# Moving the low-part subtraction of the three-way query/key split from the Vector engine to GpSimd, with a four-slot remainder buffer

A Trainium2 kernel in raw Bass, reviewed for correctness before it was run.

## The reference

~~~python
import numpy as np
import jax
import jax.numpy as jnp
def _softmax(x, axis=-1):
    return jax.nn.softmax(x, axis=axis)
def _gelu(x):
    return jax.nn.gelu(x, approximate=True)
def _silu(x):
    return jax.nn.silu(x)
def _sigmoid(x):
    return jax.nn.sigmoid(x)
def _layernorm(x, axis=-1, eps=1e-05):
    m = jnp.mean(x, axis=axis, keepdims=True)
    v = jnp.var(x, axis=axis, keepdims=True)
    return (x - m) / jnp.sqrt(v + eps)
def _scatter_add(tgt, idx, src, axis=0):
    return tgt.at[idx].add(src)
def _segment_sum(src, seg, n):
    return jax.ops.segment_sum(src, seg, n)
kernel_name = 'mk_flamingo_gated_d2_seqx_r4_e16a57'
def setup_inputs(seed: int=0):
    np.random.seed(seed)
    _w = jnp.asarray
    def _rec_inputs():
        import jax
        import jax.numpy as jnp
        _rk = jax.random.key(seed)
        x = -0.0005207 + 1.001 * jax.random.normal(jax.random.fold_in(_rk, 1), (4, 1024, 256), jnp.float32)
        _lenS = 1024 - jax.random.randint(jax.random.fold_in(_rk, 7), (4,), 0, max(1, 1024 // 4) + 1, jnp.int32)
        _lenS2 = 64 - jax.random.randint(jax.random.fold_in(_rk, 8), (4,), 0, max(1, 64 // 4) + 1, jnp.int32)
        _ctx_1024P = jax.random.normal(jax.random.fold_in(_rk, 11), (4, 16, 256), jnp.float32)
        _ctx_1024c = jax.random.dirichlet(jax.random.fold_in(_rk, 511), 0.3 * jnp.ones((16,), jnp.float32), (4, 64))
        _ctx_1024t = jnp.einsum('bsk,bkd->bsd', _ctx_1024c, _ctx_1024P)
        _ctx_1024t = _ctx_1024t * jax.lax.rsqrt(jnp.mean(jnp.square(_ctx_1024t)) + 1e-12) * 0.953939
        ctx_1024 = 2.81802e-05 + 1.00001 * (_ctx_1024t + 0.3 * jax.random.normal(jax.random.fold_in(_rk, 611), (4, 64, 256), jnp.float32))
        _validS = jnp.arange(1024)[None, :] < _lenS[:, None]
        _validS2 = jnp.arange(64)[None, :] < _lenS2[:, None]
        _causal = jnp.tril(jnp.ones((1024, 1024), dtype=bool))
        mask_Bx1x1xS2_bf1 = jnp.ones((4, 1, 1, 64), dtype=bool)
        _g = jax.random.normal(jax.random.fold_in(_rk, 9001), (2, 2), jnp.float32)
        _g = jnp.sign(_g) * jnp.maximum(jnp.abs(_g), 1.0) + (_g == 0) * 1.0
        g_xattn = _g[0]
        g_ffn = _g[1]
        return (x, ctx_1024, mask_Bx1x1xS2_bf1, g_xattn, g_ffn)
    x, ctx_1024, mask_Bx1x1xS2_bf1, g_xattn, g_ffn = _rec_inputs()
    def _L0_xattn_setup():
        import jax, jax.numpy as jnp
        import numpy as np
        D_MODEL = 256
        N_HEADS = 16
        D_HEAD = D_MODEL // N_HEADS
        def _split_heads(x):
            B, L, D = x.shape
            return x.reshape(B, L, N_HEADS, D_HEAD).transpose(0, 2, 1, 3)
        key = jax.random.key(seed)
        ks = jax.random.split(key, 6)
        B, LQ, LK = (4, 128, 1024)
        scale = 1.0 / np.sqrt(D_MODEL)
        return {'q_in': jax.random.normal(ks[0], (B, LQ, D_MODEL), dtype=jnp.float32), 'mem': jax.random.normal(ks[1], (B, LK, D_MODEL), dtype=jnp.float32), 'mem_mask': jnp.ones((B, 1, 1, LK), dtype=bool), 'Wq': jax.random.normal(ks[2], (D_MODEL, D_MODEL), dtype=jnp.float32) * scale, 'Wk': jax.random.normal(ks[3], (D_MODEL, D_MODEL), dtype=jnp.float32) * scale, 'Wv': jax.random.normal(ks[4], (D_MODEL, D_MODEL), dtype=jnp.float32) * scale, 'Wo': jax.random.normal(ks[5], (D_MODEL, D_MODEL), dtype=jnp.float32) * scale}
    _L0_xattn_all = _L0_xattn_setup()
    _L0_xattn_in = {k: v for k, v in _L0_xattn_all.items() if k in ('Wq', 'Wk', 'Wv', 'Wo')}
    del _L0_xattn_all
    def _L0_ffn_setup():
        import jax, jax.numpy as jnp
        import numpy as np
        from jax import lax
        DIM = 256
        INTER = 128
        N_EXPERTS = 16
        TOPK = 4
        ROUTE_SCALE = 2.5
        VOCAB = 8000
        def _silu_and_mul(gu):
            gate, up = jnp.split(gu, 2, axis=-1)
            return jax.nn.silu(gate) * up
        key = jax.random.key(seed)
        ks = jax.random.split(key, 8)
        x = jax.random.normal(ks[0], (2, 128, DIM), dtype=jnp.float32)
        input_ids = jax.random.randint(ks[1], (2, 128), 0, VOCAB)
        s = 0.02
        gate_w = jax.random.normal(ks[2], (N_EXPERTS, DIM), dtype=jnp.float32) * s
        gate_b = jax.random.normal(ks[3], (N_EXPERTS,), dtype=jnp.float32) * s
        w13 = jax.random.normal(ks[4], (N_EXPERTS, 2 * INTER, DIM), dtype=jnp.float32) * s
        w2 = jax.random.normal(ks[5], (N_EXPERTS, DIM, INTER), dtype=jnp.float32) * s
        w13_s = jax.random.normal(ks[6], (2 * INTER, DIM), dtype=jnp.float32) * s
        w2_s = jax.random.normal(ks[7], (DIM, INTER), dtype=jnp.float32) * s
        return {'x': x, 'input_ids': input_ids, 'gate_w': gate_w, 'gate_b': gate_b, 'w13': w13, 'w2': w2, 'w13_s': w13_s, 'w2_s': w2_s}
    _L0_ffn_all = _L0_ffn_setup()
    _L0_ffn_in = {k: v for k, v in _L0_ffn_all.items() if k in ('input_ids', 'gate_w', 'gate_b', 'w13', 'w2', 'w13_s', 'w2_s')}
    del _L0_ffn_all
    def _L1_xattn_setup():
        import jax, jax.numpy as jnp
        import numpy as np
        HEADS = 16
        key = jax.random.key(seed)
        ks = jax.random.split(key, 6)
        b, n, m, dim = (2, 512, 128, 256)
        s = dim ** (-0.5)
        return {'x': jax.random.normal(ks[0], (b, n, dim), jnp.float32), 'mem': jax.random.normal(ks[1], (b, m, dim), jnp.float32), 'Wq': jax.random.normal(ks[2], (dim, dim), jnp.float32) * s, 'Wkv': jax.random.normal(ks[3], (dim, 2 * dim), jnp.float32) * s, 'Wout': jax.random.normal(ks[4], (dim, dim), jnp.float32) * s, 'bout': jnp.zeros((dim,), jnp.float32)}
    _L1_xattn_all = _L1_xattn_setup()
    _L1_xattn_in = {k: v for k, v in _L1_xattn_all.items() if k in ('Wq', 'Wkv', 'Wout', 'bout')}
    del _L1_xattn_all
    def _L1_ffn_setup():
        import jax, jax.numpy as jnp
        import numpy as np
        LN_EPS = 0.001
        EPS = 1e-05
        QB = 128.0
        def ste_round(x):
            return x + jax.lax.stop_gradient(jnp.round(x) - x)
        key = jax.random.key(seed)
        k1, k2 = jax.random.split(key)
        x = jax.random.normal(k1, (4, 2048, 256), dtype=jnp.float32)
        weight = jax.random.normal(k2, (256, 256), dtype=jnp.float32) * 0.02
        ln_gamma = jnp.ones((256,), dtype=jnp.float32)
        ln_beta = jnp.zeros((256,), dtype=jnp.float32)
        return {'x': x, 'weight': weight, 'ln_gamma': ln_gamma, 'ln_beta': ln_beta}
    _L1_ffn_all = _L1_ffn_setup()
    _L1_ffn_in = {k: v for k, v in _L1_ffn_all.items() if k in ('weight', 'ln_gamma', 'ln_beta')}
    del _L1_ffn_all
    return {'x': x, 'ctx_1024': ctx_1024, 'mask_Bx1x1xS2_bf1': mask_Bx1x1xS2_bf1, 'g_xattn': g_xattn, 'g_ffn': g_ffn, 'L0_xattn_Wq': _L0_xattn_in['Wq'], 'L0_xattn_Wk': _L0_xattn_in['Wk'], 'L0_xattn_Wv': _L0_xattn_in['Wv'], 'L0_xattn_Wo': _L0_xattn_in['Wo'], 'L0_ffn_input_ids': _L0_ffn_in['input_ids'], 'L0_ffn_gate_w': _L0_ffn_in['gate_w'], 'L0_ffn_gate_b': _L0_ffn_in['gate_b'], 'L0_ffn_w13': _L0_ffn_in['w13'], 'L0_ffn_w2': _L0_ffn_in['w2'], 'L0_ffn_w13_s': _L0_ffn_in['w13_s'], 'L0_ffn_w2_s': _L0_ffn_in['w2_s'], 'L1_xattn_Wq': _L1_xattn_in['Wq'], 'L1_xattn_Wkv': _L1_xattn_in['Wkv'], 'L1_xattn_Wout': _L1_xattn_in['Wout'], 'L1_xattn_bout': _L1_xattn_in['bout'], 'L1_ffn_weight': _L1_ffn_in['weight'], 'L1_ffn_ln_gamma': _L1_ffn_in['ln_gamma'], 'L1_ffn_ln_beta': _L1_ffn_in['ln_beta']}
def reference(x, ctx_1024, mask_Bx1x1xS2_bf1, g_xattn, g_ffn, L0_xattn_Wq, L0_xattn_Wk, L0_xattn_Wv, L0_xattn_Wo, L0_ffn_input_ids, L0_ffn_gate_w, L0_ffn_gate_b, L0_ffn_w13, L0_ffn_w2, L0_ffn_w13_s, L0_ffn_w2_s, L1_xattn_Wq, L1_xattn_Wkv, L1_xattn_Wout, L1_xattn_bout, L1_ffn_weight, L1_ffn_ln_gamma, L1_ffn_ln_beta):
    import jax
    import jax.numpy as jnp
    def _L0_xattn_ref(q_in, mem, mem_mask, Wq, Wk, Wv, Wo):
        import jax, jax.numpy as jnp
        import numpy as np
        D_MODEL = 256
        N_HEADS = 16
        D_HEAD = D_MODEL // N_HEADS
        def _split_heads(x):
            B, L, D = x.shape
            return x.reshape(B, L, N_HEADS, D_HEAD).transpose(0, 2, 1, 3)
        q = _split_heads(q_in @ Wq.T)
        k = _split_heads(mem @ Wk.T)
        v = _split_heads(mem @ Wv.T)
        scores = jnp.einsum('bhqd,bhkd->bhqk', q, k) / jnp.sqrt(jnp.float32(D_HEAD))
        scores = jnp.where(mem_mask, scores, -jnp.inf)
        attn = jax.nn.softmax(scores, axis=-1)
        out = jnp.einsum('bhqk,bhkd->bhqd', attn, v)
        B, H, LQ, Dh = out.shape
        out = out.transpose(0, 2, 1, 3).reshape(B, LQ, H * Dh)
        return out @ Wo.T
    def _L0_ffn_ref(x, input_ids, gate_w, gate_b, w13, w2, w13_s, w2_s):
        import jax, jax.numpy as jnp
        import numpy as np
        from jax import lax
        DIM = 256
        INTER = 128
        N_EXPERTS = 16
        TOPK = 4
        ROUTE_SCALE = 2.5
        VOCAB = 8000
        def _silu_and_mul(gu):
            gate, up = jnp.split(gu, 2, axis=-1)
            return jax.nn.silu(gate) * up
        B, S, D = x.shape
        xt = x.reshape(-1, D)
        T = xt.shape[0]
        scores = jax.nn.sigmoid(xt.astype(jnp.float32) @ gate_w.T)
        biased = scores + gate_b
        _, idx = lax.top_k(biased, TOPK)
        w = jnp.take_along_axis(scores, idx, axis=-1)
        w = w / jnp.sum(w, axis=-1, keepdims=True)
        w = w * ROUTE_SCALE
        comb = jnp.zeros((T, N_EXPERTS), jnp.float32)
        comb = comb.at[jnp.arange(T)[:, None], idx].add(w)
        comb = comb.astype(x.dtype)
        def expert_body(y, args):
            w13_e, w2_e, c_e = args
            h = _silu_and_mul(xt @ w13_e.T)
            return (y + c_e[:, None] * (h @ w2_e.T), None)
        y, _ = lax.scan(expert_body, jnp.zeros_like(xt), (w13, w2, comb.T))
        y = y + _silu_and_mul(xt @ w13_s.T) @ w2_s.T
        return y.astype(x.dtype).reshape(B, S, D)
    def _L1_xattn_ref(x, mem, Wq, Wkv, Wout, bout):
        import jax, jax.numpy as jnp
        import numpy as np
        HEADS = 16
        b, n, dim = x.shape
        h = HEADS
        d = dim // h
        scale = d ** (-0.5)
        mem_len = mem.shape[1]
        q = x @ Wq
        xc = jnp.concatenate((mem, x), axis=1)
        kv = xc @ Wkv
        k, v = jnp.split(kv, 2, axis=-1)
        def to_heads(t):
            bb, nn, _ = t.shape
            return t.reshape(bb, nn, h, d).transpose(0, 2, 1, 3)
        q, k, v = (to_heads(q), to_heads(k), to_heads(v))
        dots = jnp.einsum('bhid,bhjd->bhij', q, k) * scale
        j = dots.shape[-1]
        i_idx = jnp.arange(n)[:, None]
        j_idx = jnp.arange(j)[None, :]
        mask = j_idx > i_idx + mem_len
        dots = jnp.where(mask[None, None], -jnp.inf, dots)
        attn = jax.nn.softmax(dots, axis=-1)
        out = jnp.einsum('bhij,bhjd->bhid', attn, v)
        out = out.transpose(0, 2, 1, 3).reshape(b, n, dim)
        return out @ Wout + bout
    def _L1_ffn_ref(x, weight, ln_gamma, ln_beta):
        import jax, jax.numpy as jnp
        import numpy as np
        LN_EPS = 0.001
        EPS = 1e-05
        QB = 128.0
        def ste_round(x):
            return x + jax.lax.stop_gradient(jnp.round(x) - x)
        mu = jnp.mean(x, axis=-1, keepdims=True)
        var = jnp.var(x, axis=-1, keepdims=True)
        xn = (x - mu) * jax.lax.rsqrt(var + LN_EPS) * ln_gamma + ln_beta
        beta = jnp.mean(jnp.abs(weight))
        w_q = jnp.clip(ste_round(weight / (beta + EPS)), -1.0, 1.0)
        gamma = jnp.max(jnp.abs(xn))
        xq = jnp.clip(xn * QB / gamma, -QB + EPS, QB - EPS)
        y = jnp.einsum('bsd,du->bsu', xq, w_q)
        return y * (gamma * beta / QB)
    x = x + jnp.tanh(g_xattn[0]) * _L0_xattn_ref(_layernorm(x, axis=-1), ctx_1024, mask_Bx1x1xS2_bf1, L0_xattn_Wq, L0_xattn_Wk, L0_xattn_Wv, L0_xattn_Wo)
    x = x + jnp.tanh(g_ffn[0]) * _L0_ffn_ref(_layernorm(x, axis=-1), L0_ffn_input_ids, L0_ffn_gate_w, L0_ffn_gate_b, L0_ffn_w13, L0_ffn_w2, L0_ffn_w13_s, L0_ffn_w2_s)
    x = x + jnp.tanh(g_xattn[1]) * _L1_xattn_ref(_layernorm(x, axis=-1), ctx_1024, L1_xattn_Wq, L1_xattn_Wkv, L1_xattn_Wout, L1_xattn_bout)
    x = x + jnp.tanh(g_ffn[1]) * _L1_ffn_ref(_layernorm(x, axis=-1), L1_ffn_weight, L1_ffn_ln_gamma, L1_ffn_ln_beta)
    return x
_drawn_inputs = setup_inputs
def setup_inputs(seed=0):
    import zlib
    import numpy as np
    out = dict(_drawn_inputs(seed))
    spreads = {'g_ffn': (-1.0, 0.6),
     'L1_xattn_bout': (0.0, 0.427),
     'L1_ffn_ln_gamma': (1.0, 0.6),
     'L1_ffn_ln_beta': (0.0, 1.973)}
    factors = {'L0_ffn_gate_w': 6.674,
     'L0_ffn_gate_b': 8.0,
     'L0_ffn_w13': 5.67,
     'L0_ffn_w2': 5.664,
     'L0_ffn_w13_s': 7.104,
     'L0_ffn_w2_s': 7.136}
    for name, (base, spread) in spreads.items():
        noise = np.random.default_rng([zlib.crc32(name.encode()), seed]).standard_normal(out[name].shape)
        drawn = base * np.exp(spread * noise) if base else spread * noise
        out[name] = jnp.asarray(drawn.astype(out[name].dtype))
    for name, factor in factors.items():
        out[name] = (out[name] * factor).astype(out[name].dtype)
    return out
~~~

## The kernel before

This version passed the check below.

Parts that the change does not touch are left out, as marked.

~~~python
from contextlib import ExitStack
import concourse.bass as bass
from concourse import mybir
import numpy as np
ACT = mybir.ActivationFunctionType
ALU = mybir.AluOpType
AX = mybir.AxisListType
F32, F16, BF16 = mybir.dt.float32, mybir.dt.float16, mybir.dt.bfloat16
U8, U32 = mybir.dt.uint8, mybir.dt.uint32
RADD = bass.bass_isa.ReduceOp.add
RMAX = bass.bass_isa.ReduceOp.max
P = 128
B, L, D = 4, 1024, 256
CTX = 64
H, DH = 16, 16
KH = D // P
NT = B * L // P
CH = 512
TC = CH // P
E = 16
NE = E + 1
INTER = 128
TOPK = 4
ROUTE_SCALE = 2.5
WS = 64.0
G = 4
NG = H // G
UNITS = B * NG
KEYS = CTX + L
KT = (KEYS + P - 1) // P
PARTS = 3
STACK = 6 * DH
Q_SLOTS = (0, 0, 0, 1, 1, 2)
K_SLOTS = (0, 1, 2, 0, 1, 0)
BIG = 1.0e30
SCALE = DH ** -0.5
QB = 128.0
QEPS = 1e-5
ROUND = 12582912.0
CREDIT = 4
RING = 4
class Ring:
# ... lines 43 to 57 left out
    def free(self, c, name):
# ... lines 59 to 63 left out
        return e, c * self.by.count(e) + self.moved_before[e] - self.previous[at:].count(e) + 1
def hold(eng, sem, n, tick):
    eng.wait_ge(sem, n)
    eng.sem_inc(tick, 1)
class Order:
    def __init__(self, eng, sem, base):
        self.eng, self.sem, self.base, self.n = eng, sem, base, 0
    def mark(self, ins):
        self.n += 1
        ins.then_inc(self.sem, 1)
    def wait(self):
        self.eng.wait_ge(self.sem, self.base + self.n)
    def hold(self, tick):
        hold(self.eng, self.sem, self.base + self.n, tick)
def flamingo(nc, x, ctxT, mask, g_xattn, g_ffn, wqT0, wkT0, wvT0, woT0, gwT, gb, w13T, w2T, w13sT, w2sT,
             wq1, wkv1, wout1, bout1, wf, gamma1, beta1, out):
    q_parts = nc.dram_tensor("q_parts", [B, KH, 2, PARTS, G * DH, L], BF16, kind="Internal").ap()
    k_parts = nc.dram_tensor("k_parts", [B, KH, 2, PARTS, G * DH, KEYS], BF16, kind="Internal").ap()
    v_parts = nc.dram_tensor("v_parts", [UNITS, P, KT * G * 32], F32, kind="Internal").ap()
    with ExitStack() as ctx:
        def sb(name, shape, dt):
            return ctx.enter_context(nc.sbuf_tensor(name, shape, dt))
        ps = ctx.enter_context(nc.psum_tensor("ps", [P, 8, 512], F32))
# ... lines 87 to 111 left out
        s_tick = ctx.enter_context(nc.semaphore("tick"))
# ... lines 113 to 127 left out
        LN_MARKS = 2
        def ln_vector(eng, order, c, eps, s_var, s_rstd, s_xn, free=None, dst=xn):
            for j in range(TC):
                ins = eng.bn_stats(stats[:, j, :], tile_of(c * TC + j))
# ... lines 132 to 135 left out
            order.mark(ins)
            order.wait()
            eng.tensor_scalar(ve[:], mv[:, :, 1], eps, None, ALU.add).then_inc(s_var, 1)
            eng.wait_ge(s_rstd, c + 1)
            if free:
                eng.wait_ge(*free)
            for j in range(TC):
                eng.tensor_scalar(dst[:, j, :], tile_of(c * TC + j), mv[:, j, 0:1], rstd[:, j:j + 1],
                                  ALU.subtract, ALU.mult).then_inc(s_xn, 1)
        def ln_pool(eng, c, s_var, s_rstd):
            eng.wait_ge(s_var, c + 1)
            eng.tensor_tensor(rstd[:], ve[:], half[:], ALU.pow).then_inc(s_rstd, 1)
        class Pe:
            def __init__(self, eng, ring, sems):
                self.eng, self.ring = eng, ring
                self.full_sem, self.moved_sems = sems[0], {"act": sems[1], "dve": sems[2]}
# ... lines 152 to 161 left out
            def transpose_chunk(self, c, names, s_xn):
                for kh, name in enumerate(names):
# ... lines 164 to 169 left out
                    self.full(ins)
        def credit(ins, sem, n=1):
            ins.then_inc(sem, n)
        reset(region1, region2, small)
# ... lines 174 to 193 left out
        STAGES = 4
        stage = view(region0, "stage", [P, STAGES + 1, 3 * D], F32)
        probs = (prob, view(region0, "prob_odd", [P, TC, H * CTX], F32))
        with ExitStack() as sc:
            def sem(name):
                return sc.enter_context(nc.semaphore("p_" + name))
# ... lines 200 to 225 left out
            @block.gpsimd
            def _(pool):
                nc.gpsimd.memset(ident[:], 0.0).then_inc(s_pself, 1)
                nc.gpsimd.memset(identb[:], 0.0).then_inc(s_pself, 1)
# ... lines 230 to 232 left out
                nc.gpsimd.memset(half[:], -0.5).then_inc(s_pself, 1)
                pool.wait_ge(s_pself, 5)
                for m in (ident, identb):
                    nc.gpsimd.affine_select(out=m[:], in_=m[:], compare_op=ALU.not_equal, fill=1.0, base=0,
                                            pattern=[[-1, P]], channel_multiplier=1)
                nc.gpsimd.affine_select(out=bd[:], in_=bd[:], compare_op=ALU.is_ge, fill=0.0, base=0,
                                        pattern=[[-DH, 8]], channel_multiplier=1).then_inc(s_pself, 1)
                pool.wait_ge(s_pself, 6)
                nc.gpsimd.affine_select(out=bd[:], in_=bd[:], compare_op=ALU.is_ge, fill=0.0, base=DH - 1,
                                        pattern=[[DH, 8]], channel_multiplier=-1).then_inc(s_const, 1)
# ... lines 243 to 258 left out
            def _(dve):
# ... lines 260 to 265 left out
                order.mark(nc.vector.tensor_scalar(mneg[0:1, :], mrow[0:1, :], -1.0, 3.0e38, ALU.add, ALU.mult))
                order.wait()
                order.mark(nc.vector.tensor_scalar(mneg[0:1, :], mneg[0:1, :], 10.0, None, ALU.mult))
                order.wait()
                for j in range(8):
                    nc.vector.tensor_copy(maskb[0:1, :, j * CTX:(j + 1) * CTX],
                                          mneg[0:1, :].rearrange("p (b k) -> p b k", b=B))
                dve.wait_ge(s_kT, KH)
                order.mark(nc.vector.tensor_copy(kT_sb[:], ps[:, 0:KH, 0:B * CTX]))
                order.wait()
                dve.wait_ge(s_const, 1)
                for m in range(KH):
# ... lines 278 to 304 left out
        with ExitStack() as sc:
            def sem(name):
                return sc.enter_context(nc.semaphore("a_" + name))
            queries = [("x0", "act"), ("x1", "act"), ("q0", "act"), ("q1", "act")]
            rest = [(f"pt{a}", "act") for a in range(8)] + [("oT0", "act"), ("oT1", "act"), ("o0", "dve"), ("o1", "dve")]
            CHUNKS, OF_ACT, OF_DVE = 2 * B, 14, 2
# ... lines 311 to 322 left out
            SHARED = (0, STAGES, 1)
# ... lines 324 to 346 left out
            @block.gpsimd
            def _(pool):
                def normalise(c, h):
                    for j in range(TC):
                        pool.wait_ge(s_rsum, c * TC + j + 1)
                        pr = probs[h][:, j, :].rearrange("p (h k) -> p h k", k=CTX)
                        nc.gpsimd.tensor_tensor(pr, pr, rsum[:, j, :].unsqueeze(2).to_broadcast([P, H, CTX]),
                                                ALU.mult).then_inc(s_prob, 1)
                def body(c, h, b, b_next, more):
                    if h == 0:
                        pool.wait_ge(s_act, c * OF_ACT + 4 + CREDIT)
                        nc.gpsimd.tensor_copy(vcur[:], vbd[:, bass.ds(b, 1), :].rearrange("p a n -> p (a n)")).then_inc(s_vcur, 1)
                    if more:
# ... lines 360 to 369 left out
                for part in range(PARTS):
                    pool.wait_ge(s_const, 3 + part)
                    nc.gpsimd.affine_select(out=selE[:], in_=selE[:], compare_op=ALU.not_equal, fill=1.0, base=-E * part,
                                            pattern=[[-1, E], [0, P]], channel_multiplier=1).then_inc(s_const, 1)
# ... lines 374 to 376 left out
            def _(act):
# ... lines 378 to 382 left out
                def move(rg, c, name, dst):
                    act.wait_ge(s_full, rg.full(c, name))
                    nc.scalar.activation(dst, ps[:, rg.bank(name), :], ACT.Copy).then_inc(s_act, 1)
                def move_queries(rg, c):
                    for k in range(KH):
# ... lines 388 to 420 left out
            def _(dve):
                credit(nc.vector.memset(junk[:, 2:3], 0.0), s_dve, CREDIT)
                credit(nc.vector.memset(junk[:, 3:4], 0.0), s_shift, 2)
                credit(nc.vector.memset(junk[:, 0:1], 0.0), s_staged, STAGES)
                def low(k, signal=True):
                    at_ = k[1]
                    dve.wait_ge(s_high, k[0] + 1)
# ... lines 428 to 433 left out
                def shift(c, h, j, order):
# ... lines 435 to 437 left out
                    order.mark(nc.vector.tensor_reduce(nmx[:, j, :], s3, AX.X, ALU.max, negate=True))
                    order.wait()
                    nc.vector.tensor_tensor(probs[h][:, j, :].rearrange("p (h k) -> p h k", k=CTX), s3,
                                            nmx[:, j, :].unsqueeze(2).to_broadcast([P, H, CTX]),
                                            ALU.add).then_inc(s_shift, 1)
                def row_sum(c, h, j, order):
                    dve.wait_ge(s_exp, c * TC + j + 1)
                    order.mark(nc.vector.tensor_reduce(sums[:, j, :], probs[h][:, j, :].rearrange("p (h k) -> p h k", k=CTX),
                                                       AX.X, ALU.add))
                    order.wait()
                    nc.vector.reciprocal(rsum[:, j, :], sums[:, j, :]).then_inc(s_rsum, 1)
                def add(rg, period, c):
# ... lines 450 to 460 left out
                FIRST, EACH = 2 * LN_MARKS + 2 * TC, LN_MARKS + 2 * TC
# ... lines 462 to 587 left out
        CB = 2
# ... lines 589 to 591 left out
        with ExitStack() as sc:
            def sem(name):
                return sc.enter_context(nc.semaphore("e_" + name))
# ... lines 595 to 600 left out
            FRONT, CHOOSE = 15, 7
            block = sc.enter_context(nc.Block())
            CHUNKS = 2 * B
            PER = NE // TC
# ... lines 605 to 614 left out
            @block.gpsimd
            def _(pool):
                with pool.Fori(0, NT) as f:
                    pool.wait_ge(s_var, f + 1)
                    nc.gpsimd.tensor_tensor(rstd[:, 0:1], ve[:, 0:1], half[:, 0:1], ALU.pow).then_inc(s_rstd, 1)
                    pool.wait_ge(s_nlg, f + 1)
                    nc.gpsimd.tensor_tensor(eg[:], euler[:], nlg[:], ALU.pow).then_inc(s_exp, 1)
            @block.scalar
# ... lines 623 to 651 left out
            def _(dve):
# ... lines 653 to 656 left out
                nc.vector.scalar_tensor_tensor(out=gwl[:], in0=gw_sb[:], scalar=WS, in1=gwh[:], op0=ALU.mult,
                                               op1=ALU.subtract).then_inc(s_gw, 1)
                def norm(f):
                    order = Order(dve, s_norm, f * 2)
                    order.mark(nc.vector.bn_stats(stats[:, 0, :], tile_of(f)))
                    order.hold(s_tick)
                    order.mark(nc.vector.bn_aggr(mv[:, 0, :], stats[:, 0, :]))
                    order.wait()
                    nc.vector.tensor_scalar(ve[:, 0:1], mv[:, 0, 1:2], 1e-5, None, ALU.add).then_inc(s_var, 1)
                    dve.wait_ge(s_rstd, f + 1)
                    nc.vector.tensor_scalar(xn[:, 0, :], tile_of(f), mv[:, 0, 0:1], rstd[:, 0:1],
                                            ALU.subtract, ALU.mult).then_inc(s_xn, 1)
                def low(f):
                    dve.wait_ge(s_xh, f + 1)
                    nc.vector.tensor_tensor(xl[:, :, slot(f)], xT_ps, xh[:, :, slot(f)], ALU.subtract).then_inc(s_xl, 1)
                def negate(f):
                    dve.wait_ge(s_lg, f + 1)
                    nc.vector.tensor_scalar(nlg[:], lg_ps, -1.0 / WS, None, ALU.mult).then_inc(s_nlg, 1)
                def choose(f):
                    order = Order(dve, s_front, f * FRONT)
                    def step(ins):
                        order.mark(ins)
                        order.wait()
                    dve.wait_ge(s_exp, f + 1)
                    step(nc.vector.tensor_scalar(e1[:], eg[:], 1.0, None, ALU.add))
# ... lines 682 to 691 left out
                def weigh(f):
                    order = Order(dve, s_front, f * FRONT + CHOOSE)
                    def step(ins):
                        order.mark(ins)
                        order.wait()
                    step(nc.vector.tensor_reduce(chosen[:], eq[:].rearrange("p r e -> p e r"), AX.X, ALU.add))
                    step(nc.vector.tensor_tensor(comb[:], chosen[:], sg[:], ALU.mult))
# ... lines 699 to 704 left out
                    nc.vector.tensor_tensor(cparts[:, 2 * E:3 * E], crest[:], cparts[:, E:2 * E],
                                            ALU.subtract).then_inc(s_cp, 1)
                    assert order.n + CHOOSE == FRONT, order.n
                def hidden(c, k, par):
# ... lines 709 to 715 left out
                    order.mark(nc.vector.scalar_tensor_tensor(out=h_buf[:, par, :], in0=ps[:, 5 + 2 * par, :],
                                                              scalar=1.0 / WS, in1=t, op0=ALU.mult, op1=ALU.mult))
                    order.wait()
                    order.mark(nc.vector.tensor_copy(hh[:, par, :], h_buf[:, par, :]))
                    order.wait()
                    nc.vector.tensor_tensor(hl[:, par, :], h_buf[:, par, :], hh[:, par, :], ALU.subtract).then_inc(s_h, 1)
                def tile(f, begins, finishes):
                    if begins:
# ... lines 724 to 744 left out
            def _(pe):
# ... lines 746 to 762 left out
                def gate_up(c, k, par):
# ... lines 764 to 777 left out
                    ins.then_inc(s_gu, 1)
                def down(c, k, par, last=False):
                    pe.wait_ge(s_h, c * NE + k + 1)
                    for j in range(TC):
# ... lines 782 to 786 left out
                                                   skip_group_check=True)
                    return ins
                def tile(f, begins, finishes):
                    if begins:
                        transposes(f)
                    if finishes:
                        pe.wait_ge(s_cT, f)
                        comb_transposed(f - 1, ct_early)
                    if begins:
                        logits(f)
                def chunk(c, route):
                    pe.wait_ge(s_cT, (c + 1) * TC + 1)
                    gate_up(c, 0, 0)
                    pe.wait_ge(s_yread, c + 1)
                    for a in range(2):
                        nc.tensor.matmul(ps[:, a, :], onesb[:], zeros[:], start=True, stop=False, skip_group_check=True)
                    with pe.Fori(0, TC) as t:
                        f, k = (c + 1) * TC + t, PER * t + 1
                        for i in range(PER):
                            gate_up(c, k + i, (1 + i) % 2)
                            if i == 1 and route:
                                logits(f)
                            down(c, k + i - 1, i % 2)
                            if i == 0 and route:
                                pe.wait_ge(s_cT, f + 1)
                                transposes(f)
                            if i == PER - 1 and route:
                                comb_transposed(f)
                    down(c, E, 0, last=True).then_inc(s_y, 1)
                chunks(pe, tile, chunk)
        reset(region1, region2, small)
        at["region0"] = 0
        qp = view(region0, "qp", [P, 2 * PARTS, KH, L], BF16)
        kp = view(region1, "kp", [P, 2 * PARTS, KH, KEYS], BF16)
        vs = view(region1, "vs", [P, KT, H, 32], F32)
        xch = view(region1, "xch", [P, KH, KEYS], F16)
        xcl = view(region1, "xcl", [P, KH, KEYS], F16)
        wout_sb = view(region2, "wout", [P, KH, D], F32)
        region2_base = at["region2"]
        w_sb = view(region2, "w", [P, KH, 3 * D], F32)
        wh = view(region2, "wh", [P, KH, 3 * D], F16)
        wl = view(region2, "wl", [P, KH, 3 * D], F16)
        c_sb = view(region2, "c", [P, KH, B * CTX], F32)
        ch = view(region2, "ch", [P, KH, B * CTX], F16)
        cl = view(region2, "cl", [P, KH, B * CTX], F16)
        rest = view(small, "rest", [P, 2, CH], F32)
        xn_halves = (xn, view(small, "xn_half1", [P, TC, D], F32))
        junk = view(small, "junk", [P, 4], F32)
        KCH = ((0, CH), (CH, CH), (2 * CH, CTX))
        VT = ((0, 2), (2, 2), (4, 2), (6, 1), (7, 1), (8, 1))
        with ExitStack() as sc:
            def sem(name):
                return sc.enter_context(nc.semaphore("r_" + name))
            QN = [f"q{m}{h}" for h in range(2) for m in range(KH)]
            KN = [f"k{m}{n}" for n in range(3) for m in range(KH)]
            ring = Ring([(f"x{k}{h}", "dve") for h in range(2) for k in range(KH)] + [(n, "dve") for n in QN + KN] +
                        [(f"v{n}", "act") for n in range(len(VT))])
            N_ACT, N_SPLIT = len(VT), len(QN + KN)
            s_full, s_act, s_dve = sem("bank_full"), sem("act_moved"), sem("dve_moved")
            s_var, s_rstd, s_xn = sem("var"), sem("rstd"), sem("xn")
            s_in, s_ctx, s_const, s_self = sem("in"), sem("ctx"), sem("const"), sem("self")
            s_high, s_parts, s_pstored, s_vstored = sem("high"), sem("parts"), sem("parts_stored"), sem("values_stored")
            s_whigh, s_wsplit, s_xhigh = sem("weights_high"), sem("weights_split"), sem("x_high")
            SELF = 2 * LN_MARKS + N_SPLIT
            P_STORES, V_STORES = 2 * 2 * PARTS * 16, NG * 16
            def part_of(name, b, part, m, cols):
                t = qp if name[0] == "q" else kp
                return t[:, bass.ds((b % 2) * PARTS + part, 1), m, cols].rearrange("p x n -> p (x n)")
            block = sc.enter_context(nc.Block())
            @block.sync
            def _(sp):
                for dst, src in ((w_sb[:, :, 0:D], wq1), (w_sb[:, :, D:3 * D], wkv1), (c_sb, ctxT), (wout_sb, wout1)):
                    sp.dma_start(dst, src.rearrange("(k p) n -> p k n", p=P)).then_inc(s_in, 16)
                with sp.Fori(0, B) as b:
                    hold(sp, s_parts, (b + 1) * N_SPLIT, s_tick)
                    hold(sp, s_pstored, (b + 1) * P_STORES + 1, s_tick)
                    for parts, dram in ((qp, q_parts), (kp, k_parts)):
                        for part in range(PARTS):
                            for a in range(2):
                                sp.dma_start(dram[bass.ds(b, 1), :, a, part].rearrange("x k r n -> r (x k) n"),
                                             parts[64 * a:64 * a + 64, bass.ds((b % 2) * PARTS + part, 1), :, :]
                                             .rearrange("r x k n -> r (x k) n")).then_inc(s_pstored, 16)
                    sp.wait_ge(s_act, (b + 1) * N_ACT + CREDIT)
                    for g in range(NG):
                        sp.dma_start(v_parts[bass.ds(b * NG + g, 1), :, :].rearrange("x p n -> p (x n)"),
                                     vs[:, :, G * g:G * g + G, :]).then_inc(s_vstored, 16)
                sp.wait_ge(s_pstored, (B + 1) * P_STORES + 1)
                sp.wait_ge(s_vstored, B * V_STORES + 1)
            @block.gpsimd
            def _(pool):
                credit(nc.gpsimd.memset(junk[:, 0:1], 0.0), s_vstored, 1)
                credit(nc.gpsimd.memset(junk[:, 3:4], 0.0), s_pstored, P_STORES + 1)
                nc.gpsimd.memset(vs[:, KT - 1], 0.0).then_inc(s_const, 1)
                pool.wait_ge(s_const, 1)
                nc.gpsimd.memset(vs[:, :, :, DH:32], 1.0).then_inc(s_const, 1)
                def context(b):
                    pool.wait_ge(s_act, b * N_ACT + CREDIT)
                    nc.gpsimd.tensor_copy(xch[:, :, 0:CTX], ch[:, :, bass.ds(b * CTX, CTX)])
                    nc.gpsimd.tensor_copy(xcl[:, :, 0:CTX], cl[:, :, bass.ds(b * CTX, CTX)]).then_inc(s_ctx, 1)
                for h in range(2):
                    ln_pool(nc.gpsimd, h, s_var, s_rstd)
                pool.wait_ge(s_wsplit, 1)
                with pool.Fori(0, B - 1) as b:
                    context(b)
                    for h in range(2):
                        ln_pool(nc.gpsimd, (b + 1) * 2 + h, s_var, s_rstd)
                context(B - 1)
            @block.scalar
            def _(act):
                credit(nc.scalar.activation(junk[:, 1:2], half[:, 0:1], ACT.Copy), s_act, CREDIT)
                act.wait_ge(s_const, 2)
                act.wait_ge(s_in, 4 * 16)
                nc.scalar.activation(wh[:], w_sb[:], ACT.Copy, scale=WS)
                nc.scalar.activation(ch[:], c_sb[:], ACT.Copy).then_inc(s_whigh, 1)
                with act.Fori(0, B) as b:
                    for h in range(2):
                        for k in range(KH):
                            act.wait_ge(s_full, ring.full(b, f"x{k}{h}"))
                            nc.scalar.activation(xch[:, k, CTX + h * CH:CTX + (h + 1) * CH], ps[:, ring.bank(f"x{k}{h}"), :],
                                                 ACT.Copy).then_inc(s_xhigh, 1)
                    act.wait_ge(s_pstored, b * P_STORES + 1)
                    for name in QN + KN:
                        m, n = int(name[1]), int(name[2])
                        off, size = KCH[n]
                        act.wait_ge(s_full, ring.full(b, name))
                        nc.scalar.activation(part_of(name, b, 0, m, slice(off, off + size)),
                                             ps[:, ring.bank(name), 0:size], ACT.Copy, scale=1.0 / WS).then_inc(s_high, 1)
                    act.wait_ge(s_vstored, b * V_STORES + 1)
                    for n, (t0, nt) in enumerate(VT):
                        rows = P if t0 < KT - 1 else KEYS - (KT - 1) * P
                        act.wait_ge(s_full, ring.full(b, f"v{n}"))
                        nc.scalar.activation(vs[0:rows, t0:t0 + nt, :, 0:DH],
                                             ps[0:rows, ring.bank(f"v{n}"), 0:nt * D].rearrange("p (t h d) -> p t h d", t=nt, d=DH),
                                             ACT.Copy, scale=1.0 / WS).then_inc(s_act, 1)
            @block.vector
            def _(dve):
                credit(nc.vector.memset(junk[:, 2:3], 0.0), s_dve, CREDIT)
                def normalise(order, b, h):
                    ln_vector(nc.vector, order, b * 2 + h, 1e-5, s_var, s_rstd, s_xn, dst=xn_halves[h])
                def batch(b, more):
                    order = Order(dve, s_self, b * SELF + 2 * LN_MARKS)
                    for h in range(2):
                        for k in range(KH):
                            dve.wait_ge(s_xhigh, b * 2 * KH + h * KH + k + 1)
                            cols = slice(CTX + h * CH, CTX + (h + 1) * CH)
                            nc.vector.tensor_tensor(xcl[:, k, cols], ps[:, ring.bank(f"x{k}{h}"), :], xch[:, k, cols],
                                                    ALU.subtract).then_inc(s_dve, 1)
                    if more:
                        normalise(order, b + 1, 0)
                    for i, name in enumerate(QN + KN):
                        m, n = int(name[1]), int(name[2])
                        off, size = KCH[n]
                        parts = [part_of(name, b, part, m, slice(off, off + size)) for part in range(PARTS)]
                        dve.wait_ge(s_high, b * N_SPLIT + i + 1)
                        nc.vector.scalar_tensor_tensor(out=rest[:, i % 2, 0:size], in0=ps[:, ring.bank(name), 0:size],
                                                       scalar=1.0 / WS, in1=parts[0], op0=ALU.mult,
                                                       op1=ALU.subtract).then_inc(s_dve, 1)
                        dve.wait_ge(s_dve, ring.moved(b, name)[1])
                        order.mark(nc.vector.tensor_copy(parts[1], rest[:, i % 2, 0:size]))
                        order.wait()
                        nc.vector.tensor_tensor(parts[2], rest[:, i % 2, 0:size], parts[1],
                                                ALU.subtract).then_inc(s_parts, 1)
                    if more:
                        normalise(order, b + 1, 1)
                    assert not more or order.n == SELF
                order = Order(dve, s_self, 0)
                for h in range(2):
                    normalise(order, 0, h)
                dve.wait_ge(s_whigh, 1)
                nc.vector.scalar_tensor_tensor(out=wl[:], in0=w_sb[:], scalar=WS, in1=wh[:], op0=ALU.mult, op1=ALU.subtract)
                nc.vector.tensor_tensor(cl[:], c_sb[:], ch[:], ALU.subtract).then_inc(s_wsplit, 1)
                with dve.Fori(0, B - 1) as b:
                    batch(b, True)
                batch(B - 1, False)
            @block.tensor
            def _(eng):
                pe = Pe(nc.tensor, ring, (s_full, s_act, s_dve))
                with eng.Fori(0, B) as b:
                    for h in range(2):
                        for k in range(KH):
                            name = f"x{k}{h}"
                            pe.wait_free(b, name)
                            for j in range(TC):
                                if k == 0:
                                    eng.wait_ge(s_xn, (b * 2 + h) * TC + j + 1)
                                ins = nc.tensor.transpose(pe.slot(name)[:, j * P:(j + 1) * P], xn_halves[h][:, j, k * P:(k + 1) * P], ident[:])
                            pe.full(ins)
                    pe.wait_moved(b, "x11")
                    eng.wait_ge(s_wsplit, 1)
                    for name in QN + KN:
                        m, n = int(name[1]), int(name[2])
                        off, size = KCH[n]
                        pe.wait_free(b, name)
                        if name == KN[0]:
                            eng.wait_ge(s_ctx, b + 1)
                        w0, x0 = (0, CTX + off) if name[0] == "q" else (D, off)
                        n = 0
                        for kh in range(KH):
                            for wt, xt in ((wh, xch), (wh, xcl), (wl, xch)):
                                ins = nc.tensor.matmul(pe.slot(name)[:, 0:size], wt[:, kh, w0 + m * P:w0 + (m + 1) * P],
                                                       xt[:, kh, x0:x0 + size], start=n == 0, stop=n == 5)
                                n += 1
                        pe.full(ins)
                    for n, (t0, nt) in enumerate(VT):
                        pe.wait_free(b, f"v{n}")
                        for t in range(t0, t0 + nt):
                            rows = min(P, KEYS - t * P)
# ... lines 994 to 1005 left out
        NBUF = 3
# ... lines 1007 to 1019 left out
        S_BANKS, O_BANK = (0, 1, 6), 7
        FREE = len(S_BANKS)
        MR = STACK + PARTS
        S_SHARE, MT_SHARE = 0.80, 0.85
        AHEAD = 10
# ... lines 1025 to 1047 left out
        FIRST_T = sum(k == 0 for k, _ in t_list)
# ... lines 1049 to 1080 left out
        RINGED = ("S", "mT", "S2", "oT")
        def ringed(items):
            return sum(p[0] in RINGED for p in items)
        N_RING, N_FIRST = ringed(plan), ringed(first_plan)
        assert N_RING % len(S_BANKS) == 0 and len(t_list) % 2 == 0 and len(steps) % 2 == 0
        with ExitStack() as sc:
            def sem(name):
                return sc.enter_context(nc.semaphore("c_" + name))
# ... lines 1089 to 1093 left out
            LOADS = 13 * 16
            SELF = 6
            block = sc.enter_context(nc.Block())
            TRIPLES = (UNITS - 1) // NBUF
# ... lines 1098 to 1132 left out
            @block.gpsimd
            def _(pool):
                credit(nc.gpsimd.memset(junk[:, 0:1], 0.0), s_pv, 2)
                nc.gpsimd.memset(diag[:], 0.0).then_inc(s_const, 1)
                pool.wait_ge(s_const, 2)
                nc.gpsimd.affine_select(out=diag[:], in_=diag[:], compare_op=ALU.is_ge, fill=-BIG, base=0,
                                        pattern=[[0, G], [-1, P]], channel_multiplier=1).then_inc(s_const, 1)
# ... lines 1140 to 1158 left out
            def _(act):
                credit(nc.scalar.activation(junk[:, 1:2], half[:, 0:1], ACT.Copy), s_exp, 2)
                credit(nc.scalar.activation(junk[:, 3:4], half[:, 0:1], ACT.Copy), s_omoved, 1)
                def move_o(u, hf):
                    act.wait_ge(s_pv, u * len(steps) + 2 + (first_half if hf == 0 else len(steps)))
                    nc.scalar.activation(oTs[:, hf * CH:(hf + 1) * CH], ps[:, O_BANK, :], ACT.Copy).then_inc(s_omoved, 1)
                def body(u, r, i):
# ... lines 1166 to 1183 left out
            def _(dve):
                credit(nc.vector.memset(junk[:, 2:3], 0.0), s_sread, FREE)
                nc.vector.memset(ka[STACK:MR], 1.0).then_inc(s_const, 1)
                def consume(base, marks, items, u, first=N_FIRST):
                    order = Order(dve, s_self, marks)
                    n = 0
                    for kind, i in items:
# ... lines 1191 to 1194 left out
                        if kind in ("S", "S2"):
# ... lines 1196 to 1199 left out
                            if kind == "S" and i == len(s_list) - 1:
                                dve.wait_ge(s_sread, base + n + 1 + FREE)
                                nc.vector.tensor_reduce(nm[:, 0:4], nmp[:, 0:4, :, 0:2], AX.X, ALU.max, negate=True)
                                order.mark(nc.vector.tensor_reduce(nm[:, 4:8], nmp[:, 4:8, :, :], AX.X, ALU.max, negate=True))
                                order.wait()
                                order.mark(nc.vector.tensor_copy(mparts[:, :, 0:G], nm[:]))
                                order.wait()
                                order.mark(nc.vector.tensor_tensor(nrest[:], nm[:], mparts[:, :, 0:G], ALU.subtract))
                                order.wait()
                                order.mark(nc.vector.tensor_copy(mparts[:, :, G:2 * G], nrest[:]))
                                order.wait()
                                nc.vector.tensor_tensor(mparts[:, :, 2 * G:3 * G], nrest[:], mparts[:, :, G:2 * G],
                                                        ALU.subtract).then_inc(s_mp, 1)
                        elif kind == "mT":
                            nc.vector.tensor_copy(mTs[:, :], bank[0:PARTS * G, :].bitcast(BF16)).then_inc(s_sread, 1)
                        else:
                            o3 = bank.rearrange("p (t c) -> p t c", c=32)
                            order.mark(nc.vector.reciprocal(rc[:, i], o3[:, :, DH]))
                            order.wait()
                            nc.vector.tensor_tensor(
                                o_norm[:, bass.ds(u, 1), 4 * i:4 * i + 4, :].rearrange("p a t (h d) -> p (a t h) d", d=DH),
# ... lines 1221 to 1230 left out
            def _(pe):
                def run(items, base, u, r, i_, first=N_FIRST):
# ... lines 1233 to 1238 left out
                    for kind, i in items:
# ... lines 1240 to 1284 left out
                        else:
# ... lines 1286 to 1293 left out
                            else:
                                pe.wait_ge(s_exp, u * len(t_list) + 2 + last + 1)
                            for h in range(G):
                                ins = nc.tensor.matmul(ps[32 * h:32 * h + 32, O_BANK, q0 - hf * CH:q0 - hf * CH + nq],
# ... lines 1298 to 1319 left out
        with ExitStack() as sc:
            def sem(name):
                return sc.enter_context(nc.semaphore("o_" + name))
            def products(h):
                return [(f"{n}{k}{h}", e) for n, e in (("w", "act"), ("o", "dve"), ("x", "act")) for k in range(2)]
            CHUNKS = 2 * B
# ... lines 1326 to 1338 left out
            @block.gpsimd
            def _(pool):
                with pool.Fori(0, CHUNKS) as c:
                    ln_pool(nc.gpsimd, c, s_var, s_rstd)
            @block.scalar
            def _(act):
# ... lines 1345 to 1348 left out
                def move_w(rg, period, h):
                    for k in range(KH):
                        act.wait_ge(s_full, rg.full(period, f"w{k}{h}"))
                        nc.scalar.activation(onT[:, k, :], ps[:, rg.bank(f"w{k}{h}"), :], ACT.Copy).then_inc(s_act, 1)
                def move_x(rg, period, names, c):
                    for k, name in enumerate(names):
# ... lines 1355 to 1429 left out
        with ExitStack() as sc:
            def sem(name):
                return sc.enter_context(nc.semaphore("f_" + name))
# ... lines 1433 to 1435 left out
            @block.gpsimd
            def _(pool):
                pool.wait_ge(s_part, 1)
                nc.gpsimd.partition_all_reduce(sc1[:, 2:3], sc1[:, 0:1], P, RMAX).then_inc(s_all, 1)
                nc.gpsimd.partition_all_reduce(sc1[:, 3:4], sc1[:, 1:2], P, RADD).then_inc(s_all, 1)
            @block.vector
            def _(dve):
                order = Order(dve, s_self, 0)
                def step(ins):
                    order.mark(ins)
                    order.wait()
                order.mark(nc.vector.tensor_reduce(sc1[:, 0:1], gmx[:], AX.X, ALU.max))
                order.wait()
                nc.vector.tensor_reduce(sc1[:, 1:2], wf_sb[:], AX.XY, ALU.add, apply_absolute_value=True).then_inc(s_part, 1)
                dve.wait_ge(s_all, 2)
# ... lines 1451 to 1463 left out
                def quantise(c, h):
                    inner = Order(dve, s_self, base + c)
                    inner.mark(nc.vector.tensor_scalar(xq[:, h], xgT[:, :, bass.ds(c * CH, CH)], sc1[:, 5:6], QB - QEPS,
                                                       ALU.mult, ALU.min))
                    inner.wait()
                    nc.vector.tensor_scalar(xq[:, h], xq[:, h], -(QB - QEPS), None, ALU.max).then_inc(s_xq, 1)
                def add(c, h):
                    dve.wait_ge(s_y, c + 1)
# ... lines 1472 to 1502 left out
def kernel(**inputs):
# ... lines 1504 to 1523 left out
    for name, v in ins.items():
        v = np.ascontiguousarray(v)
        arrays["in_" + name] = v
        args.append(nc.dram_tensor("in_" + name, v.shape, _mybir.dt.from_np(v.dtype), kind="ExternalInput").ap())
    args.append(nc.dram_tensor("out", (B * L, D), F32, kind="ExternalOutput").ap())
# ... lines 1529 to 1532 left out
~~~

## The change

The projection phase splits each query and key block into three bf16 parts. The change takes the last subtraction off the Vector engine and gives it to GpSimd, which has spare time between its layer-norm steps. A new semaphore `s_middle` tells GpSimd that a remainder and its middle part are ready. `rest` grows to `RESTS = 4` slots, and `s_parts`, opened with a credit of four, returns slots to the Vector engine.

~~~diff
--- before.py
+++ after.py
@@ -828,9 +828,10 @@
         wl = view(region2, "wl", [P, KH, 3 * D], F16)
         c_sb = view(region2, "c", [P, KH, B * CTX], F32)
         ch = view(region2, "ch", [P, KH, B * CTX], F16)
         cl = view(region2, "cl", [P, KH, B * CTX], F16)
-        rest = view(small, "rest", [P, 2, CH], F32)
+        RESTS = 4
+        rest = view(small, "rest", [P, RESTS, CH], F32)
         xn_halves = (xn, view(small, "xn_half1", [P, TC, D], F32))
         junk = view(small, "junk", [P, 4], F32)
         KCH = ((0, CH), (CH, CH), (2 * CH, CTX))
         VT = ((0, 2), (2, 2), (4, 2), (6, 1), (7, 1), (8, 1))
@@ -845,10 +846,11 @@
             s_full, s_act, s_dve = sem("bank_full"), sem("act_moved"), sem("dve_moved")
             s_var, s_rstd, s_xn = sem("var"), sem("rstd"), sem("xn")
             s_in, s_ctx, s_const, s_self = sem("in"), sem("ctx"), sem("const"), sem("self")
             s_high, s_parts, s_pstored, s_vstored = sem("high"), sem("parts"), sem("parts_stored"), sem("values_stored")
+            s_middle = sem("middle")
             s_whigh, s_wsplit, s_xhigh = sem("weights_high"), sem("weights_split"), sem("x_high")
-            SELF = 2 * LN_MARKS + N_SPLIT
+            SELF = 2 * LN_MARKS
             P_STORES, V_STORES = 2 * 2 * PARTS * 16, NG * 16
             def part_of(name, b, part, m, cols):
                 t = qp if name[0] == "q" else kp
                 return t[:, bass.ds((b % 2) * PARTS + part, 1), m, cols].rearrange("p x n -> p (x n)")
@@ -857,9 +859,9 @@
             def _(sp):
                 for dst, src in ((w_sb[:, :, 0:D], wq1), (w_sb[:, :, D:3 * D], wkv1), (c_sb, ctxT), (wout_sb, wout1)):
                     sp.dma_start(dst, src.rearrange("(k p) n -> p k n", p=P)).then_inc(s_in, 16)
                 with sp.Fori(0, B) as b:
-                    hold(sp, s_parts, (b + 1) * N_SPLIT, s_tick)
+                    hold(sp, s_parts, (b + 1) * N_SPLIT + RESTS, s_tick)
                     hold(sp, s_pstored, (b + 1) * P_STORES + 1, s_tick)
                     for parts, dram in ((qp, q_parts), (kp, k_parts)):
                         for part in range(PARTS):
                             for a in range(2):
@@ -875,8 +877,9 @@
             @block.gpsimd
             def _(pool):
                 credit(nc.gpsimd.memset(junk[:, 0:1], 0.0), s_vstored, 1)
                 credit(nc.gpsimd.memset(junk[:, 3:4], 0.0), s_pstored, P_STORES + 1)
+                credit(nc.gpsimd.memset(junk[:, 1:2], 0.0), s_parts, RESTS)
                 nc.gpsimd.memset(vs[:, KT - 1], 0.0).then_inc(s_const, 1)
                 pool.wait_ge(s_const, 1)
                 nc.gpsimd.memset(vs[:, :, :, DH:32], 1.0).then_inc(s_const, 1)
                 def context(b):
@@ -885,13 +888,22 @@
                     nc.gpsimd.tensor_copy(xcl[:, :, 0:CTX], cl[:, :, bass.ds(b * CTX, CTX)]).then_inc(s_ctx, 1)
                 for h in range(2):
                     ln_pool(nc.gpsimd, h, s_var, s_rstd)
                 pool.wait_ge(s_wsplit, 1)
+                def low_parts(b):
+                    for i, name in enumerate(QN + KN):
+                        m, n = int(name[1]), int(name[2])
+                        off, size = KCH[n]
+                        middle, low = (part_of(name, b, part, m, slice(off, off + size)) for part in (1, 2))
+                        pool.wait_ge(s_middle, b * N_SPLIT + i + 1)
+                        nc.gpsimd.tensor_tensor(low, rest[:, i % RESTS, 0:size], middle, ALU.subtract).then_inc(s_parts, 1)
                 with pool.Fori(0, B - 1) as b:
                     context(b)
-                    for h in range(2):
-                        ln_pool(nc.gpsimd, (b + 1) * 2 + h, s_var, s_rstd)
+                    ln_pool(nc.gpsimd, (b + 1) * 2, s_var, s_rstd)
+                    low_parts(b)
+                    ln_pool(nc.gpsimd, (b + 1) * 2 + 1, s_var, s_rstd)
                 context(B - 1)
+                low_parts(B - 1)
             @block.scalar
             def _(act):
                 credit(nc.scalar.activation(junk[:, 1:2], half[:, 0:1], ACT.Copy), s_act, CREDIT)
                 act.wait_ge(s_const, 2)
@@ -936,17 +948,16 @@
                     for i, name in enumerate(QN + KN):
                         m, n = int(name[1]), int(name[2])
                         off, size = KCH[n]
                         parts = [part_of(name, b, part, m, slice(off, off + size)) for part in range(PARTS)]
+                        last = i - RESTS if i >= RESTS else max(j for j in range(N_SPLIT) if j % RESTS == i) - N_SPLIT
+                        dve.wait_ge(s_parts, b * N_SPLIT + last + 1 + RESTS)
                         dve.wait_ge(s_high, b * N_SPLIT + i + 1)
-                        nc.vector.scalar_tensor_tensor(out=rest[:, i % 2, 0:size], in0=ps[:, ring.bank(name), 0:size],
+                        nc.vector.scalar_tensor_tensor(out=rest[:, i % RESTS, 0:size], in0=ps[:, ring.bank(name), 0:size],
                                                        scalar=1.0 / WS, in1=parts[0], op0=ALU.mult,
                                                        op1=ALU.subtract).then_inc(s_dve, 1)
                         dve.wait_ge(s_dve, ring.moved(b, name)[1])
-                        order.mark(nc.vector.tensor_copy(parts[1], rest[:, i % 2, 0:size]))
-                        order.wait()
-                        nc.vector.tensor_tensor(parts[2], rest[:, i % 2, 0:size], parts[1],
-                                                ALU.subtract).then_inc(s_parts, 1)
+                        nc.vector.tensor_copy(parts[1], rest[:, i % RESTS, 0:size]).then_inc(s_middle, 1)
                     if more:
                         normalise(order, b + 1, 1)
                     assert not more or order.n == SELF
                 order = Order(dve, s_self, 0)
~~~

## The check

The check is the build for the chip, then a run in the instruction-level simulator with its race detector on. The run must end, and the outputs must be finite and agree with the reference within bounds. The ways it can end:

A. it passes
B. a data race: two accesses to the same memory (SBUF, PSUM or DRAM) that nothing orders, a PSUM bank conflict among them
C. a semaphore race: a wait that different increments can meet, or an increment or clear that is not ordered with a wait and can change what the wait sees
D. deadlock or hang: instructions wait on each other for ever, whether the build finds the cycle, the simulator stops, or the run times out
E. NaN or inf turns up in an output or on the way
F. wrong values: finite, but they differ from the reference by more than the check allows
G. a read of memory that was never written or still holds another tile's data, or an access out of bounds
H. the build refuses the kernel: no space, an operand or instruction that the hardware rules do not allow, or a check of the builder such as low-precision accumulation
I. the chip stops the program with an error

## The review, before the run

**`s_parts` counts.** `N_SPLIT` is 10 (4 query and 6 key blocks). The credit adds 4 and each `low` adds 1, all from GpSimd in program order. For i = 0..3, `last` is -2, -1, -4, -3, because slots 0 to 3 were last used by blocks 8, 9, 6 and 7. In trip 0 the Vector engine therefore waits for 3, 4, 1, 2, all met by the credit. Block 4 waits for 5, which means low 0 is done. In trip 1, block 0 waits for 10 - 2 + 1 + 4 = 13, which is the credit plus lows 0 to 8. SP waits for `(b + 1) * N_SPLIT + RESTS`, or 14 in trip 0, which is all ten lows. These are right.

**`rest` reuse.** The Vector engine rewrites slot `i % RESTS` only after the `s_parts` wait. That low itself waited for `s_middle`, so both the Vector engine's copy and GpSimd's read of the old remainder are finished. Safe.

**`s_middle`.** There is one increment per block, and the wait is `b * N_SPLIT + i + 1`. The copy follows `dve.wait_ge(s_dve, ring.moved(b, name)[1])`, so the remainder has landed as well. Safe.

**`qp` and `kp` slots.** ACT waits on `s_pstored` before it overwrites a slot of batch b-2. GpSimd inherits that order through `s_high` and then `s_middle`. SP's wait on `s_parts` covers all three parts by the same chain. Safe.

**Deadlock.** GpSimd runs context, first `ln_pool`, ten lows, second `ln_pool`. The Vector engine runs `normalise(.., 0)`, ten splits, `normalise(.., 1)`. The orders match, and the last batch has no layer norm on either side. Safe.

**`s_self`.** The marks per split are gone. Two `normalise` calls give 2 * `LN_MARKS` = 4 = `SELF`, so the assert and the bases agree.

**Operands and numerics.** GpSimd touches only SBUF, with an fp32 remainder minus a bf16 middle written as bf16. This is the same arithmetic as before. Shapes and slices come from the same `part_of`.

**Space.** `rest` grows from 4 KiB to 8 KiB per partition in `small`, next to the 4 KiB of `xn_half1`. The size of `small` is not shown, so some build risk remains.

**`junk`.** This is the place that deserves the least trust. It has four columns, and before the change every credit instruction of this block had its own: GpSimd 0 and 3, ACT 1, Vector 2. The new line is `credit(nc.gpsimd.memset(junk[:, 1:2], 0.0), s_parts, RESTS)`. ACT opens the same block with `credit(nc.scalar.activation(junk[:, 1:2], half[:, 0:1], ACT.Copy), s_act, CREDIT)`.

Both write the same four bytes on all 128 partitions. GpSimd reaches its memset after two other memsets and no wait. ACT's activation is its first instruction in the block, also with no wait.

GpSimd's first wait, `pool.wait_ge(s_const, 1)`, comes after the memset. ACT's first wait, `act.wait_ge(s_const, 2)`, comes after the activation. The only later link from ACT to GpSimd is `s_act` in `context`, which is too late. The Trainium skill's architecture overview says engines run in parallel and are ordered only by semaphores, so this is an unordered write against a write.

Nobody reads the value, so the output would not change. A race detector judges ordering, not use, and all four columns are already taken.

Chances: A 6%, B 84%, C 2%, D 1%, E 0.5%, F 0.5%, G 0.5%, H 5%, I 0.5%.

Forecast: B

## The result

The version failed with a data race.

~~~text
RaceCondition: Single-core race (core 0)
WRITE(small) without proper synchronization with prior op WRITE(small) which is Activation instruction #395, but this WRITE is only synchronized with Activation instructions through #394.
Prior Instruction I-4057 : ACT Activation out=[dt.float32@small_set+3073:[[6656, 128], [1, 1]]] in=[dt.float32@half_set:[[4, 128], [1, 1]], 0, 1, 0] func=ActivationFunctionType.Copy  update:S[r_act_moved]+=4
Current Instruction I-3813 :  PL Memset out=[dt.float32@small_set+3073:[[6656, 128], [1, 1]]] mode=Const constant=0  update:S[r_parts]+=4
~~~

## The repair

A later version passed the same check. Against the failing version:

~~~diff
--- before.py
+++ after.py
@@ -826,19 +826,19 @@
         w_sb = view(region2, "w", [P, KH, 3 * D], F32)
         wh = view(region2, "wh", [P, KH, 3 * D], F16)
         wl = view(region2, "wl", [P, KH, 3 * D], F16)
         c_sb = view(region2, "c", [P, KH, B * CTX], F32)
         ch = view(region2, "ch", [P, KH, B * CTX], F16)
         cl = view(region2, "cl", [P, KH, B * CTX], F16)
         RESTS = 4
         rest = view(small, "rest", [P, RESTS, CH], F32)
         xn_halves = (xn, view(small, "xn_half1", [P, TC, D], F32))
-        junk = view(small, "junk", [P, 4], F32)
+        junk = view(small, "junk", [P, 5], F32)
         KCH = ((0, CH), (CH, CH), (2 * CH, CTX))
         VT = ((0, 2), (2, 2), (4, 2), (6, 1), (7, 1), (8, 1))
         with ExitStack() as sc:
             def sem(name):
                 return sc.enter_context(nc.semaphore("r_" + name))
             QN = [f"q{m}{h}" for h in range(2) for m in range(KH)]
             KN = [f"k{m}{n}" for n in range(3) for m in range(KH)]
             ring = Ring([(f"x{k}{h}", "dve") for h in range(2) for k in range(KH)] + [(n, "dve") for n in QN + KN] +
                         [(f"v{n}", "act") for n in range(len(VT))])
@@ -872,19 +872,19 @@
                     for g in range(NG):
                         sp.dma_start(v_parts[bass.ds(b * NG + g, 1), :, :].rearrange("x p n -> p (x n)"),
                                      vs[:, :, G * g:G * g + G, :]).then_inc(s_vstored, 16)
                 sp.wait_ge(s_pstored, (B + 1) * P_STORES + 1)
                 sp.wait_ge(s_vstored, B * V_STORES + 1)
             @block.gpsimd
             def _(pool):
                 credit(nc.gpsimd.memset(junk[:, 0:1], 0.0), s_vstored, 1)
                 credit(nc.gpsimd.memset(junk[:, 3:4], 0.0), s_pstored, P_STORES + 1)
-                credit(nc.gpsimd.memset(junk[:, 1:2], 0.0), s_parts, RESTS)
+                credit(nc.gpsimd.memset(junk[:, 4:5], 0.0), s_parts, RESTS)
                 nc.gpsimd.memset(vs[:, KT - 1], 0.0).then_inc(s_const, 1)
                 pool.wait_ge(s_const, 1)
                 nc.gpsimd.memset(vs[:, :, :, DH:32], 1.0).then_inc(s_const, 1)
                 def context(b):
                     pool.wait_ge(s_act, b * N_ACT + CREDIT)
                     nc.gpsimd.tensor_copy(xch[:, :, 0:CTX], ch[:, :, bass.ds(b * CTX, CTX)])
                     nc.gpsimd.tensor_copy(xcl[:, :, 0:CTX], cl[:, :, bass.ds(b * CTX, CTX)]).then_inc(s_ctx, 1)
                 for h in range(2):
                     ln_pool(nc.gpsimd, h, s_var, s_rstd)
~~~

## Which parts matter

Each of these was run through the same check:

- only the part of the repair at lines 835 to 835 (from `junk = view(small, "junk", [P, 4], F32)`) of the failing version: failed with a data race, as before
- only the part of the repair at lines 881 to 881 (from `credit(nc.gpsimd.memset(junk[:, 1:2], 0.0), s_parts, RESTS)`) of the failing version: was refused by the build ("IndexError: slice (Some(4), Some(5), None) for dimension 1 is out of range [0, 4] for [128, 4] /   line 1540, in kernel: flamingo(nc, *args) /   line 877, in flamingo: @block.gpsimd")

## Why

**The fault.** The change opens `s_parts` with `credit(nc.gpsimd.memset(junk[:, 1:2], 0.0), s_parts, RESTS)`. In the same block ACT starts with `credit(nc.scalar.activation(junk[:, 1:2], half[:, 0:1], ACT.Copy), s_act, CREDIT)`. Both instructions write column 1 of `junk` on all 128 partitions.

Neither instruction waits on the other. GpSimd issues its memset after two other credit memsets, and its first wait, `pool.wait_ge(s_const, 1)`, comes after it. ACT's activation is its first instruction in the block, and its first wait, `act.wait_ge(s_const, 2)`, comes after that. The waits that later tie the two engines together cannot order these two writes, because each stands before its own engine's first wait.

**The message.** `small_set+3073` can be counted out from the `view` calls, if the views follow each other from the start of `small` after the reset. `rest` takes 4 × 512 = 2048 fp32 elements and `xn_half1` takes 4 × 256 = 1024. `junk` then starts at 3072 and its column 1 is 3073.

The `update:` fields name the two credits: `S[r_act_moved]+=4` is `s_act` with `CREDIT`, and `S[r_parts]+=4` is `s_parts` with `RESTS`. The detector knew GpSimd to be ordered after Activation instructions only through #394, and the conflicting activation is #395.

The other three columns were also taken: 0 and 3 by GpSimd for `s_vstored` and `s_pstored`, and 2 by the Vector engine for `s_dve`. A fifth credit writer had no column of its own.

**The repair.** The memset moves to `junk[:, 4:5]`, and `junk` grows to `[P, 5]`. Moving the memset removes the shared address. Widening makes that address exist.

The runs of parts show that both are needed. With only the widening, GpSimd still writes column 1 and the race stays. With only the new column, the build refuses with `slice (Some(4), Some(5), None) for dimension 1 is out of range [0, 4]`.

This is a cure and not a mask. The memset serves only to carry an increment, and after the repair no two credits in this block share a column, so there is nothing left to order.

**What has nothing to do with it.** The four-slot `rest`, `s_middle`, the `last` arithmetic, SP's `+ RESTS`, `SELF = 2 * LN_MARKS` and the new order of GpSimd's work are all unchanged in the repaired version, which passed.

**What the evidence does not settle.** No run shows which write would land last. Which earlier wait brought GpSimd up to Activation #394 is not shown either. Keeping the shared column and adding a wait between the two engines should also satisfy the detector (not run).

## On a chip

Harm on a chip is unlikely: the two writes differ in value (`half` holds -0.5, the memset writes 0.0), but no line shown reads `junk`, and each increment hangs on its own instruction whichever write lands last. This rests on the code shown, part of which is left out; nothing was run on a chip.

## The review in hindsight

The forecast was right, and so was the cause. The deciding step was listing who owned each column of `junk` before the change, finding column 1 already taken by ACT, and then placing both engines' first waits after the two writes. It also kept apart whether the value is used and whether the writes are ordered: "A race detector judges ordering, not use".

One statement is wrong without changing the outcome: "The only later link from ACT to GpSimd is `s_act` in `context`". An earlier link exists. ACT raises `s_whigh`, the Vector engine waits with `dve.wait_ge(s_whigh, 1)` and then raises `s_wsplit`, and GpSimd runs `pool.wait_ge(s_wsplit, 1)` before `context`. `s_high` followed by `s_middle` is a further link. All of them come after the memset, so the conclusion holds.

The review left the size of `small` open as a build risk. The tool's access pattern steps 6656 fp32 elements per partition, and `junk` sits near 3072, so space was not the problem.

## What to carry to other kernels

When a change adds an instruction whose only purpose is to carry a semaphore increment, treat its dummy output as a real write. List every engine's use of that scratch buffer within the block, and give each dummy write its own bytes or a wait between them. A wait that its own engine makes after the dummy write does not hold that write back, and a value that nobody reads still counts in the race check. When the new column lies past the end of the buffer, widen the buffer in the same edit; here either half alone failed.
